# A change to a kernel

A Trainium2 kernel in raw Bass. Each change is traced through the code before it is run; then its result is given, and at the end why.

## The inputs

From the reference program:

~~~python
kernel_name = 'mk_decoder_preln_d1_seqx_r8_5bb291'
~~~

The reference program's inputs, by name, type and shape:

~~~text
x: float32 [8, 256, 128]
ctx_1024: float32 [8, 256, 128]
L0_attn_norm_w: float32 [128]
L0_attn_Wq: float32 [128, 1024]
L0_attn_Wkv: float32 [128, 2048]
L0_attn_Wout: float32 [1024, 128]
L0_attn_Wg: float32 [128, 16]
L0_ffn_Wg: float32 [128, 12]
L0_ffn_Wup: float32 [12, 128, 512]
L0_ffn_bup: float32 [12, 512]
L0_ffn_Wdown: float32 [12, 512, 128]
L0_ffn_bdown: float32 [12, 128]
~~~

## The kernel

This version passes the check below. Parts that the changes do not touch are left out, as marked.

~~~python
from contextlib import ExitStack
import numpy as np
import concourse.bass as bass
from concourse import mybir
F32 = mybir.dt.float32
F32R = mybir.dt.float32r
BF16 = mybir.dt.bfloat16
I32 = mybir.dt.int32
ALU = mybir.AluOpType
ACT = mybir.ActivationFunctionType
AX = mybir.AxisListType
P = 128
B, S, D = 8, 256, 128
T = S // P
NT = B * T
H, DH = 16, 64
PAIRS = H // 2
VW = DH + 1
BLOCKS = 3
RH, RD = 16, 8
HALF = RH * RD * RD // 2
E, HID, TOPK = 12, 512, 3
HC = HID // P
N = B * S
SLOTS = 256
HALVES = SLOTS // P
TILES = (N * TOPK + E * (SLOTS - 1)) // SLOTS
DEPTH = 6
AHEAD = 4
GROUPS = -(-TILES // DEPTH)
TILES = GROUPS * DEPTH
CAP = N + SLOTS
PAD = S + SLOTS
ROWS = E * CAP + SLOTS
ROW = D + 1
SKIP = 1 << 20
FOUT = 4
SCALE = DH ** -0.5
NEG = -3.0e38
FOUND = 3.0e38
LN_EPS = 1e-5
RMS_EPS = float(np.finfo(np.float32).eps)
MAGIC = float(0x5F3759DF)
MAX8 = 8
LGW = E + MAX8
def retention_tables():
# ... lines 47 to 54 left out
    sign = np.tile([-1.0, 1.0], half)
# ... lines 56 to 61 left out
def bc(ap, dim, n):
    shape = list(ap.shape)
    return ap.unsqueeze(dim).broadcast_to(shape[:dim] + [n] + shape[dim:])
def decoder(nc, x, ctx, norm_w, wq, wkv, wout, wg, f_wg, f_wup, f_bup, f_wdown, f_bdown, tables, out):
    with ExitStack() as stack:
        def sb(name, shape, dt=F32):
            return stack.enter_context(nc.sbuf_tensor(name, shape, dt))
        def bank(name):
            return stack.enter_context(nc.psum_tensor(name, [P, 512], F32))
        def sem(name):
            return stack.enter_context(nc.semaphore(name))
# ... lines 73 to 202 left out
        xb = bank("xb")
# ... lines 204 to 215 left out
        pe_S, pe_T, pe_PV, pe_OT, pe_Z, pe_XT, pe_G, pe_V, pe_OUT, pe_RET, pe_XN, pe_LG = (
            sem(n) for n in ("pe_S", "pe_T", "pe_PV", "pe_OT", "pe_Z", "pe_XT", "pe_G", "pe_V", "pe_OUT",
                             "pe_RET", "pe_XN", "pe_LG"))
        v_nm, v_split, v_xlo, v_z, v_norm, v_V, v_x1, v_x2, v_xn2, v_ret, v_xc3, v_xn3, v_lg, v_dl, v_cw, v_xrn, v_chain = (
            sem(n) for n in ("v_nm", "v_split", "v_xlo", "v_z", "v_norm", "v_V", "v_x1", "v_x2", "v_xn2", "v_ret", "v_xc3", "v_xn3",
                             "v_lg", "v_dl", "v_cw", "v_xrn", "v_chain"))
        a_P, a_z, a_hi_wv, a_PT, a_oT, a_V, a_xT, a_xN, a_ge, a_xn3T, a_el = (
            sem(n) for n in ("a_P", "a_z", "a_hi_wv", "a_PT", "a_oT", "a_V", "a_xT", "a_xN", "a_ge", "a_xn3T", "a_el"))
        p_kv, p_q, p_sum, p_ret, p_pack, p_keep, p_cell, p_chain = (
            sem(n) for n in ("p_kv", "p_q", "p_sum", "p_ret", "p_pack", "p_keep", "p_cell", "p_chain"))
        pe_CNT, v_hit, v_filled, v_slot, v_pad, v_plan, v_fin = (sem(n) for n in ("pe_CNT", "v_hit", "v_filled", "v_slot", "v_pad", "v_plan", "v_fin"))
        f_T, f_xg, f_up, f_gelu, f_dn, f_y, f_out = (
            sem(n) for n in ("f_T", "f_xg", "f_up", "f_gelu", "f_dn", "f_y", "f_out"))
        xs = nc.dram_tensor("tokens_by_expert", (ROWS, ROW), F32, kind="Internal").ap()
        ys = nc.dram_tensor("results_by_token", (TOPK * N, D), F32, kind="Internal").ap()
        def at(b, per, k):
            if isinstance(b, tuple):
                return b[0] * per + (b[1] * per + k)
            return b * per + k
        def wait(eng, s, value):
            if not isinstance(value, int) or value > 0:
                eng.wait_ge(s, value)
        def back(b):
            return (b[0], b[1] - 1) if isinstance(b, tuple) else b - 1
        def after(b):
            return (b[0], b[1] + 1) if isinstance(b, tuple) else b + 1
        def tile_of(b, t):
            return (b[0] * T + (b[1] * T + t)) if isinstance(b, tuple) else b * T + t
        def lagged(cur, prev, s, lag):
            b = cur if s >= lag else prev
            if b is None:
                return None
            return b, (s - lag) % PAIRS
        block = stack.enter_context(nc.Block())
        @block.sync
        def _(sp):
# ... lines 252 to 271 left out
            def load(g):
                for u in range(DEPTH):
                    t = (g[0] * DEPTH + (g[1] * DEPTH + u)) if isinstance(g, tuple) else g * DEPTH + u
                    wait(sp, f_y, at(back(g), DEPTH, u + 1) if g != 0 else 0)
                    r = sp.value_load(plan[0:1, 0, bass.ds(t, 1)], min_val=0, max_val=E * CAP)
                    e = sp.value_load(plan[0:1, 1, bass.ds(t, 1)], min_val=0, max_val=E - 1)
                    sp.dma_start(wup_sb[:, u, :], f_wup[bass.ds(e, 1)].rearrange("a p n -> p (a n)")).then_inc(ld_e[u], 16)
                    sp.dma_start(wdn_sb[:, u, :, :], dn_v[bass.ds(e, 1)].rearrange("a p c d -> p (a c) d")).then_inc(ld_e[u], 16)
                    if g == 0 and u == 0:
                        sp.wait_ge(dispatched, (1 + B * T * TOPK) * 16)
                    sp.dma_start(xg[:, u, :, :], xs[bass.ds(r, SLOTS), :].rearrange("(a p) w -> p a w", p=P)).then_inc(ld_e[u], 16)
# ... lines 283 to 299 left out
        def _(pool):
# ... lines 301 to 328 left out
            LINKS = 3 + 1 + 3
            BASE = 6
            def rotate(b, link0, src, dst, which):
                c, s = tab[:, 2 * which], tab[:, 2 * which + 1]
                def pairs(a):
                    return a.rearrange("p t (n two) -> p t n two", two=2)
                pool.tensor_tensor(kq1[:, :, :], src[:, :, :], c, ALU.mult).then_inc(p_chain, 1)
                for a, o in ((0, 1), (1, 0)):
                    pool.tensor_tensor(pairs(kq2[:, :, :])[:, :, :, a], pairs(src[:, :, :])[:, :, :, o],
                                       pairs(s)[:, :, :, a], ALU.mult).then_inc(p_chain, 1)
                pool.wait_ge(p_chain, at(b, LINKS, BASE + link0 + 3))
                return pool.tensor_tensor(dst[:, :, :], kq1[:, :, :], kq2[:, :, :], ALU.add)
            def outer(b):
                pool.wait_ge(ld_ctx, at(b, 16, 16))
                wait(pool, pe_RET, at(b, 4, 0))
                rotate(b, 0, ctx_b, kt, 1).then_inc(p_chain, 1)
                pool.wait_ge(p_chain, at(b, LINKS, BASE + 4))
                for t in range(T):
                    k = kt[:, t, :].rearrange("p (h d) -> p h d", h=RH)
                    v = ctx_b[:, t, :].rearrange("p (h e) -> p h e", h=RH)
                    o = kv[:, t, :, :].rearrange("p a (h d e) -> p (a h) d e", d=RD, e=RD)
                    ins = pool.tensor_tensor(o, bc(k, 3, RD), bc(v, 2, RD), ALU.mult)
                ins.then_inc(p_kv, 1)
            def retained(b):
                for t in range(T):
                    for half in range(2):
                        pool.wait_ge(v_ret, at(b, 4, 2 * t + half + 1))
                        n = 2 * (2 * t + half)
                        q4, q2 = sum4[:, :, :], sum2[:, :, :]
                        pr = prod[:, half, :].rearrange("p (n d) -> p n d", d=RD)
                        pool.tensor_tensor(q4, pr[:, :, 0:4], pr[:, :, 4:8], ALU.add).then_inc(p_sum, 1)
                        pool.wait_ge(p_sum, at(b, 8, n + 1))
                        pool.tensor_tensor(q2, q4[:, :, 0:2], q4[:, :, 2:4], ALU.add).then_inc(p_sum, 1)
                        pool.wait_ge(p_sum, at(b, 8, n + 2))
                        pool.tensor_tensor(ret[:, t, half * 64:(half + 1) * 64], q2[:, :, 0], q2[:, :, 1], ALU.add).then_inc(p_ret, 1)
            def queries(b):
                pool.wait_ge(v_xn2, at(b, 1, 1))
                rotate(b, 4, xn2, qt, 0).then_inc(p_q, 1)
            def carry(n):
                return pool.tensor_tensor(spare_p[:, n:n + 1], tri[:, 0:1], tri[:, 0:1], ALU.mult)
            def pack(b):
                pool.wait_ge(v_xn3, at(b, 1, 1))
                wait(pool, dispatched, at(b, 16 * T * TOPK, 16))
                carry(0)
                for t in range(T):
                    ins = pool.tensor_copy(packed[:, t, :, 0:D], bc(xn3[:, t, :], 1, TOPK))
                ins.then_inc(p_pack, 1)
            def dispatch(b):
                if b == B - 1:
                    pool.wait_ge(padded, E * 16)
                pool.wait_ge(v_slot, at(b, 1, 1))
                pool.wait_ge(p_pack, at(b, 1, 1))
                carry(1)
                for t in range(T):
                    for k in range(TOPK):
                        pool.indirect_dma_start(
                            out=xs, out_offset=bass.IndirectOffsetOnAxis(ap=slot_i[:, t, k:k + 1], axis=0),
                            in_=packed[:, t, k, :], in_offset=None).then_inc(dispatched, 16)
            def keep(b):
                pool.wait_ge(v_x2, at(b, 1, 1))
                carry(2)
                pool.tensor_copy(x_all[:, bass.ds(tile_of(b, 0), T), :], x2b[:, :, :]).then_inc(p_keep, 1)
# ... lines 391 to 403 left out
            def send(g):
                for u in range(DEPTH):
                    pool.wait_ge(p_cell, at(g, DEPTH, u + 1))
                    pool.wait_ge(f_y, at(g, DEPTH, u + 1))
                    carry(3).then_inc(p_cell, 1)
                    for a in range(HALVES):
                        pool.indirect_dma_start(
                            out=ys, out_offset=bass.IndirectOffsetOnAxis(ap=row_i[:, u, a:a + 1], axis=0),
                            in_=y_sb[:, u, a, :], in_offset=None,
                            bounds_check=TOPK * N - 1, oob_is_err=False).then_inc(scattered[u], 16)
            with pool.Fori(0, GROUPS) as i:
                send((i, 0))
        @block.scalar
        def _(act):
            def wT_out(s):
                act.wait_ge(pw_T, s + 1)
                act.activation(wT[:, s % 2, :, :].rearrange("p a d -> p (a d)"), tb[s % 2][:, 0:2 * P], ACT.Copy).then_inc(aw_T, 1)
            wT_out(0)
            for s in range(PAIRS):
                if s + 1 < PAIRS:
                    wT_out(s + 1)
                act.wait_ge(pw_A, s + 1)
                for h in range(2):
                    act.activation(a_sb[:, 2 * s + h, :], pair_bank[s % 2][h][:, 0:P], ACT.Copy)
                    ins = act.activation(a_hi[:, 2 * s + h, :], pair_bank[s % 2][h][:, 0:P], ACT.Copy)
                ins.then_inc(aw_A, 1)
            act.wait_ge(pw_A, PAIRS + 1)
            act.activation(bup_sb[:, :, :].rearrange("p e c -> p (e c)"), s0[:, 0:E * HC], ACT.Copy).then_inc(aw_A, 1)
            act.wait_ge(ld_w, 32)
            act.activation(wv_hi[:, :], wkv_sb[:, H * DH:], ACT.Copy).then_inc(a_hi_wv, 1)
            act.wait_ge(ld_c, 48)
            def xT_out(b):
                act.wait_ge(pe_XT, at(b, 1, 1))
                act.activation(xN[:, :], zb[:, S:2 * S], ACT.Copy, scale=normw_sb[:, 0:1])
                act.activation(xN_hi[:, :], zb[:, S:2 * S], ACT.Copy, scale=normw_sb[:, 0:1]).then_inc(a_xN, 1)
            def next_x(b):
                act.wait_ge(v_xlo, at(b, 1, 1))
                if b != 0:
                    act.wait_ge(pe_S, at(back(b), PAIRS, PAIRS))
                act.activation(xT_hi[:, :], xN_hi[:, :], ACT.Copy)
                act.activation(xT_lo[:, :], xN_lo[:, :], ACT.Copy).then_inc(a_xT, 1)
            def z_out(b, s):
                act.wait_ge(pe_Z, at(b, PAIRS, s + 1))
                act.activation(z_hi[:, :, :].rearrange("p h j -> p (h j)"), zb[:, :], ACT.Copy).then_inc(a_z, 1)
            def probs(b, s):
                act.wait_ge(v_nm, at(b, PAIRS, s + 1))
                w = s % 2
                for h in range(2):
                    act.activation(p_sb[:, w, h, 0:P], s0[:, h * P:(h + 1) * P], ACT.Exp,
                                   bias=nmx[:, w, 0, h:h + 1], scale=SCALE)
                    ins = act.activation(p_sb[:, w, h, P:3 * P], s1[w][:, h * S:(h + 1) * S], ACT.Exp,
                                         bias=nmx[:, w, 1, h:h + 1], scale=SCALE)
                ins.then_inc(a_P, 1)
            def pT_out(b, s):
                act.wait_ge(pe_T, at(b, PAIRS, s + 1))
                for h in range(2):
                    ins = act.activation(pT[:, s % 2, h, :], tb[h][:, 0:BLOCKS * P], ACT.Copy)
                ins.then_inc(a_PT, 1)
            def oT_out(b, s):
                act.wait_ge(pe_OT, at(b, PAIRS, s + 1))
                act.activation(oT[:, s, :, :].rearrange("p t i -> p (t i)"), zb[:, 0:S], ACT.Copy).then_inc(a_oT, 1)
            def v_out(b, n, src, t, half):
                act.wait_ge(pe_V, at(b, 4, n))
                act.activation(v_sb[:, t, half * 8:half * 8 + 8, 0:DH], src[:, :].rearrange("p (h d) -> p h d", h=8), ACT.Copy).then_inc(a_V, 1)
            def step(cur, prev, nxt, s):
                if cur is not None and s + 1 < PAIRS:
                    z_out(cur, s + 1)
                elif cur is not None and nxt is not None:
                    z_out(nxt, 0)
                if prev is not None and s == 7:
                    act.wait_ge(pe_XN, at(prev, 1, 1))
                    act.activation(xn3T[:, :], xb[:, 0:S], ACT.Copy).then_inc(a_xn3T, 1)
                if (w := lagged(cur, prev, s, 1)) and (cur is not None or s < 1):
                    pT_out(*w)
                if cur is not None:
                    if s == 7 and nxt is not None:
                        next_x(nxt)
                    if s == 1:
                        act.wait_ge(pe_G, at(cur, 1, 1))
                        act.activation(gexp[:, :, :].rearrange("p t h -> p (t h)"), xb[:, 32:32 + T * H], ACT.Exp, scale=-1.0).then_inc(a_ge, 1)
                    probs(cur, s)
                if (w := lagged(cur, prev, s, 3)) and (cur is not None or s < 3):
                    oT_out(*w)
                if s == 3 and nxt is not None:
                    xT_out(nxt)
                if cur is not None:
                    if s == 1:
                        v_out(cur, 1, xb, 0, 0)
                        v_out(cur, 4, tb[1], 1, 0)
                if prev is not None:
                    if s == 7:
                        act.wait_ge(v_dl, at(prev, 1, 1))
                        act.activation(el[:, :, :], dl[:, :, :], ACT.Exp).then_inc(a_el, 1)
            xT_out(0)
            z_out(0, 0)
            next_x(0)
            for s in range(PAIRS):
                step(0, None, 1, s)
            with act.Fori(0, B - 2) as i:
                for s in range(PAIRS):
                    step((i, 1), (i, 0), (i, 2), s)
            for s in range(PAIRS):
                step(B - 1, B - 2, None, s)
            for s in range(PAIRS):
                step(None, B - 1, None, s)
            def gelu(g, u):
                act.wait_ge(ld_b[u], at(g, 32, 32))
                for j in range(2):
                    act.wait_ge(f_up, at(g, 2 * DEPTH, 2 * u + j + 1))
                    for m in range(2):
                        n = 2 * j + m
                        ins = act.activation(hT[:, u % 2, n, :], (s1, tb)[u % 2][j][:, m * SLOTS:(m + 1) * SLOTS],
                                             ACT.Gelu, bias=bup_now[:, u, n:n + 1])
                    ins.then_inc(f_gelu, 1)
            def biases(g, u):
                t = (g[0] * DEPTH + (g[1] * DEPTH + u)) if isinstance(g, tuple) else g * DEPTH + u
                if g != 0:
                    act.wait_ge(f_y, at(back(g), DEPTH, u + 1))
                e = act.value_load(plan[0:1, 1, bass.ds(t, 1)], min_val=0, max_val=E - 1)
                act.dma_start(bup_now[:, u, :], bup_sb[:, bass.ds(e, 1), :].rearrange("p a c -> p (a c)")).then_inc(ld_b[u], 16)
                act.dma_start(bdn_now[:, u, :], f_bdown[bass.ds(e, 1), :].broadcast_to([P, D])).then_inc(ld_b[u], 16)
            def tiles(g, last):
                for u in range(DEPTH):
                    gelu(g, u)
                    if u + AHEAD < DEPTH:
                        biases(g, u + AHEAD)
                    elif not last:
                        biases(after(g), u + AHEAD - DEPTH)
            act.wait_ge(v_plan, 1)
            for u in range(AHEAD):
                biases(0, u)
            tiles(0, False)
            with act.Fori(0, GROUPS - 2) as i:
                tiles((i, 1), False)
            tiles(GROUPS - 1, True)
        @block.tensor
        def _(pe):
            pe.wait_ge(consts, 5)
            pe.wait_ge(ld_w, 32)
            def weights_T(s):
                wait(pe, aw_T, s - 1)
                for q, w in ((0, wq_sb), (1, wkv_sb)):
                    ins = pe.transpose(tb[s % 2][:, q * P:(q + 1) * P], w[:, s * P:(s + 1) * P], ident[:, :])
                ins.then_inc(pw_T, 1)
            weights_T(0)
            for s in range(PAIRS):
                if s + 1 < PAIRS:
                    weights_T(s + 1)
                pe.wait_ge(aw_T, s + 1)
# ... lines 553 to 564 left out
            def x_T(b):
                pe.wait_ge(v_xrn, at(b, 1, 1))
                for t in range(T):
                    ins = pe.transpose(zb[:, S + t * P:S + (t + 1) * P], xrn[:, t, :], ident[:, :])
                ins.then_inc(pe_XT, 1)
            def split_product(o, lhs, rhs, last):
                for n, (l, m) in enumerate(((0, 0), (0, 1), (1, 0))):
                    ins = pe.matmul(o, lhs[l], rhs[m], start=(n == 0), stop=(last and n == 2), skip_group_check=True)
                return ins
            def z_of(b, s, turned, nxt):
                wait(pe, a_oT, turned)
                if s == 0:
                    pe.wait_ge(v_xlo, at(b, 1, 1))
                if s == 1:
                    pe.wait_ge(a_xT, at(b, 1, 1))
                if nxt is not None and s == 5:
                    pe.wait_ge(a_xN, at(nxt, 1, 1))
                if b == 0 and s < 2:
                    pe.wait_ge(v_split, s + 1)
                wait(pe, v_z, at(b, PAIRS, s))
                if s == 3:
                    pe.wait_ge(v_V, at(b, 2, 1))
                for h in range(2):
                    ins = split_product(zb[:, h * S:(h + 1) * S], (a_hi[:, 2 * s + h, :], a_lo[:, 2 * s + h, :]),
                                        (xT_hi[:, :], xT_lo[:, :]) if s else (xN_hi[:, :], xN_lo[:, :]), True)
                ins.then_inc(pe_Z, 1)
            def scores(b, s):
                pe.wait_ge(v_z, at(b, PAIRS, s + 1))
                if s == 0:
                    pe.wait_ge(a_xT, at(b, 1, 1))
                wait(pe, a_P, at(b, PAIRS, s - 1))
                w = s % 2
                s1v = s1[w][:, :].rearrange("p (h j) -> p h j", h=2)
                s0v = s0[:, 0:S].rearrange("p (h j) -> p h j", h=2)
                split_product(s1v, (xT_hi[:, P:2 * P], xT_lo[:, P:2 * P]), (z_hi[:, :, :], z_lo[:, :, :]), False)
                pe.matmul(s1v[:, :, P:2 * P], ident16[:, :], mask16[:, :, :], start=False, stop=True, skip_group_check=True)
                wait(pe, a_P, at(b, PAIRS, s))
                split_product(s0v, (xT_hi[:, 0:P], xT_lo[:, 0:P]), (z_hi[:, :, 0:P], z_lo[:, :, 0:P]), False)
                pe.matmul(s0v, ident16[:, :], mask16[:, :, :], start=False, stop=True, skip_group_check=True).then_inc(pe_S, 1)
            def turn(b, s):
                pe.wait_ge(a_P, at(b, PAIRS, s + 1))
                wait(pe, a_PT, at(b, PAIRS, s))
                if s == 1:
                    pe.wait_ge(v_V, at(b, 2, 2))
                    pe.wait_ge(a_V, at(b, 2, 2))
                for h in range(2):
                    for k in range(BLOCKS):
                        ins = pe.transpose(tb[h][:, k * P:(k + 1) * P], p_sb[:, s % 2, h, k * P:(k + 1) * P], ident[:, :])
                ins.then_inc(pe_T, 1)
            def weigh(b, s):
                pe.wait_ge(a_PT, at(b, PAIRS, s + 1))
                wait(pe, v_norm, at(b, PAIRS, s))
                if s == 0:
                    pe.wait_ge(v_V, at(b, 2, 2))
                    pe.wait_ge(a_V, at(b, 2, 2))
                for h in range(2):
                    for qt_, blocks in ((0, (0,)), (1, (1, 2))):
                        for n, k in enumerate(blocks):
                            c = (qt_ * 2 + h) * VW
                            ins = pe.matmul(ob[:, c:c + VW], pT[:, s % 2, h, k * P:(k + 1) * P],
                                            v_sb[:, n, 2 * s + h, :], start=(n == 0), stop=(n == len(blocks) - 1))
                ins.then_inc(pe_PV, 1)
            def o_turn(b, s, z_out_of, nxt):
                pe.wait_ge(v_norm, at(b, PAIRS, s + 1))
                wait(pe, v_z, z_out_of)
                wait(pe, a_oT, at(b, PAIRS, s))
                if nxt is not None:
                    x_T(nxt)
                for t in range(T):
                    ins = pe.transpose(zb[:, t * P:(t + 1) * P], o_sb[:, s % 2, t, :], ident[:, :])
                ins.then_inc(pe_OT, 1)
            def gates(b, prev):
                if prev is not None:
                    pe.wait_ge(v_filled, at(prev, 1, 1))
                for t in range(T):
                    ins = pe.matmul(xb[:, 32 + t * H:32 + (t + 1) * H], xN[:, t * P:(t + 1) * P], wg_sb[:, :], start=True, stop=True)
                ins.then_inc(pe_G, 1)
            def values(b, prev):
                pe.wait_ge(a_ge, at(b, 1, 1))
                if b == 0:
                    pe.wait_ge(v_split, 3)
                plan = ((xb, 0, 0), (zb, 1, 1), (tb[0], 0, 1), (tb[1], 1, 0))
                for n, (dst, t, half) in enumerate(plan):
                    if n == 1:
                        pe.wait_ge(v_z, at(b, PAIRS, 3))
                        if prev is not None:
                            pe.wait_ge(a_oT, at(prev, PAIRS, 7))
                    if n == 2:
                        pe.wait_ge(a_PT, at(b, PAIRS, 1))
                    c, k = slice(t * P, (t + 1) * P), slice(half * 512, half * 512 + 512)
                    split_product(dst[:, :], (xT_hi[:, c], xT_lo[:, c]), (wv_hi[:, k], wv_lo[:, k]), True).then_inc(pe_V, 1)
            def project(cur, b, pairs):
                if cur is not None:
                    pe.wait_ge(a_V, at(cur, 2, 1))
                pe.wait_ge(a_oT, at(b, PAIRS, pairs[-1] + 1))
                for t in range(T):
                    for s in pairs:
                        ins = pe.matmul(xb[:, t * P:(t + 1) * P], oT[:, s, t, :], wout_sb[:, s, :],
                                        start=(t == 0 and s == 0), stop=(s == PAIRS - 1), skip_group_check=True)
                return ins
            def state(b, t, half):
                n = 2 * t + half
                if n == 0:
                    pe.wait_ge(v_x1, at(b, 1, 1))
                    pe.wait_ge(p_kv, at(b, 1, 1))
                else:
                    pe.wait_ge(v_ret, at(b, 4, n))
                if t:
                    pe.matmul(xb[:, :], ones[:, :], kv[:, 0, half, :], start=True, stop=False)
                pe.matmul(xb[:, :], tri[:, :], kv[:, t, half, :], start=(t == 0), stop=True).then_inc(pe_RET, 1)
            def ffn_in(b):
                pe.wait_ge(v_xc3, at(b, 1, 1))
                pe.wait_ge(v_ret, at(b, 4, 4))
                for t in range(T):
                    ins = pe.transpose(xb[:, t * P:(t + 1) * P], xc3[:, t, :], ident[:, :])
                ins.then_inc(pe_XN, 1)
            def logits(b):
                pe.wait_ge(a_xn3T, at(b, 1, 1))
                for t in range(T):
                    ins = pe.matmul(xb[:, t * E:(t + 1) * E], xn3T[:, t * P:(t + 1) * P], fwg_sb[:, :], start=True, stop=True)
                ins.then_inc(pe_LG, 1)
            def counts(b):
                pe.wait_ge(v_hit, at(b, 1, 1))
                o = [xb[:, 64 + n * E:64 + (n + 1) * E] for n in range(3)]
                pe.matmul(o[0], tri16[:, :], hit16[:, 0, :], start=True, stop=True)
                pe.matmul(o[1], ones16[:, :], hit16[:, 0, :], start=True, stop=False)
                pe.matmul(o[1], tri16[:, :], hit16[:, 1, :], start=False, stop=True)
                pe.matmul(o[2], ones16[:, :], hit16[:, 0, :], start=True, stop=False)
                pe.matmul(o[2], ones16[:, :], hit16[:, 1, :], start=False, stop=True).then_inc(pe_CNT, 1)
            def step(cur, prev, nxt, s):
                if cur is not None:
                    scores(cur, s)
                if prev is not None:
                    if s == 3:
                        project(cur, prev, [PAIRS - 1]).then_inc(pe_OUT, 1)
                    if s in (4, 5):
                        state(prev, s - 4, 0)
                done = at(prev, PAIRS, PAIRS + s - 3) if s < 4 and prev is not None else at(cur, PAIRS, s - 3) if cur is not None else 0
                z_seen = 0 if prev is None else at(prev, PAIRS, PAIRS)
                if cur is not None and s + 1 < PAIRS:
                    z_of(cur, s + 1, done, nxt)
                    z_seen = at(cur, PAIRS, s + 2)
                elif cur is not None:
                    z_seen = at(cur, PAIRS, PAIRS)
                    if nxt is not None:
                        z_of(nxt, 0, done, None)
                        z_seen = at(nxt, PAIRS, 1)
                if cur is not None and s == 1:
                    gates(cur, prev)
                if prev is not None and s == 7:
                    ffn_in(prev)
                if (w := lagged(cur, prev, s, 1)) and (cur is not None or s < 1):
                    turn(*w)
                if prev is not None and s == 2:
                    project(cur, prev, list(range(PAIRS - 1)))
                if prev is not None and s == 7:
                    logits(prev)
                if (w := lagged(cur, prev, s, 2)) and (cur is not None or s < 2):
                    weigh(*w)
                if (w := lagged(cur, prev, s, 3)) and (cur is not None or s < 3):
                    o_turn(*w, z_seen, nxt if s == 3 else None)
                if cur is not None:
                    if s == 1:
                        values(cur, prev)
                if prev is not None:
                    if s in (4, 5):
                        state(prev, s - 4, 1)
                    if s == 7:
                        counts(prev)
            x_T(0)
            z_of(0, 0, 0, None)
            for s in range(PAIRS):
                step(0, None, 1, s)
            with pe.Fori(0, B - 2) as i:
                for s in range(PAIRS):
                    step((i, 1), (i, 0), (i, 2), s)
            for s in range(PAIRS):
                step(B - 1, B - 2, None, s)
            for s in range(PAIRS):
                step(None, B - 1, None, s)
            def turn_tokens(g, u):
                pe.wait_ge(ld_e[u], at(g, 16 * 3, 16 * 3))
                wait(pe, f_xg, at(g, DEPTH, u - 1))
                for a in range(HALVES):
                    ins = pe.transpose((xb, s0)[u % 2][:, a * P:(a + 1) * P], xg[:, u, a, 0:D], ident[:, :])
                ins.then_inc(f_T, 1)
            def up(g, u):
                pe.wait_ge(f_xg, at(g, DEPTH, u + 1))
                wait(pe, f_gelu, at(g, 2 * DEPTH, 2 * (u - 1)))
                for n in range(HC):
                    ins = pe.matmul((s1, tb)[u % 2][n // 2][:, (n % 2) * SLOTS:(n % 2 + 1) * SLOTS],
                                    wup_sb[:, u, n * P:(n + 1) * P], xgT[:, u % 2, :], start=True, stop=True)
                    if n % 2:
                        ins.then_inc(f_up, 1)
            def down(g, u):
                pe.wait_ge(f_gelu, at(g, 2 * DEPTH, 2 * (u + 1)))
                wait(pe, f_y, at(g, DEPTH, u - 1))
                for a in range(HALVES):
                    for n in range(HC):
                        ins = pe.matmul((zb, ob)[u % 2][:, a * D:(a + 1) * D], hT[:, u % 2, n, a * P:(a + 1) * P],
                                        wdn_sb[:, u, n, :], start=(n == 0), stop=(n == HC - 1))
                ins.then_inc(f_dn, 1)
            def tiles(g, first, last):
                for u in range(DEPTH):
                    if u < DEPTH - 1:
                        turn_tokens(g, u + 1)
                    elif not last:
                        turn_tokens(after(g), 0)
                    up(g, u)
                    if u:
                        down(g, u - 1)
                    elif not first:
                        down(back(g), DEPTH - 1)
            turn_tokens(0, 0)
            tiles(0, True, False)
            with pe.Fori(0, GROUPS - 2) as i:
                tiles((i, 1), False, False)
            tiles(GROUPS - 1, False, True)
            down(GROUPS - 1, DEPTH - 1)
        @block.vector
        def _(dve):
            dve.memset(ones[:, :], 1.0).then_inc(consts_v, 1)
            dve.memset(v_sb[:, :, :, DH:VW], 1.0).then_inc(consts_v, 1)
            dve.memset(lg[:, :, E:LGW], NEG).then_inc(consts_v, 1)
            dve.memset(pick[:, :, TOPK:MAX8], NEG).then_inc(consts_v, 1)
            dve.memset(ones16[:, :], 1.0).then_inc(consts_v, 1)
            dve.wait_ge(tables_ready, 7)
            dve.tensor_copy(filled[:, :], region[:, :]).then_inc(v_filled, 1)
            def rsqrt(link, out_, val, n):
                y, a, t = nwy[:, 0:n], nwa[:, 0:n], nwt[:, 0:n]
                link(dve.tensor_single_scalar(t.bitcast(I32), val.bitcast(I32), 1, ALU.logical_shift_right))
                link(dve.tensor_scalar(y.bitcast(I32), t.bitcast(I32), -1.0, MAGIC, ALU.mult, ALU.add))
                for k in range(3):
                    link(dve.scalar_tensor_tensor(a, y, -0.5, y, ALU.mult, ALU.mult))
                    link(dve.scalar_tensor_tensor(t, a, 1.0, val, ALU.mult, ALU.mult))
                    link(dve.scalar_tensor_tensor(y if k < 2 else out_, t, 1.5, y, ALU.add, ALU.mult))
            n1 = [0]
            def link1(ins):
                n1[0] += 1
                ins.then_inc(stat1, 1)
                dve.wait_ge(stat1, n1[0])
            dve.wait_ge(ld_x, 16)
            for n in range(NT):
                ins = dve.bn_stats(st6[:, n, :], x_all[:, n, :])
            link1(ins)
            for n in range(NT):
                ins = dve.bn_aggr(mv[:, n, :], st6[:, n, :])
            link1(ins)
            link1(dve.tensor_scalar(r_ln[:, :], mv[:, :, 1], LN_EPS, None, ALU.add))
            rsqrt(link1, r_ln[:, :], r_ln[:, :], NT)
            link1(dve.tensor_tensor(ms[:, :], r_ln[:, :], r_ln[:, :], ALU.mult))
# ... lines 816 to 819 left out
            CHAIN = 66
            sent = [0]
            def chain(i=None):
                def link(ins, carry=False):
                    sent[0] += 1
                    ins.then_inc(v_chain, 1)
                    dve.wait_ge(v_chain, sent[0] if i is None else i * CHAIN + sent[0])
                    if carry:
                        dve.memset(spare[:, :], 0.0)
                return link
            def norm_in(b):
                wait(dve, pe_XT, at(b, 1, 0))
                for t in range(T):
                    n = tile_of(b, t)
                    ins = dve.tensor_scalar(xrn[:, t, :], x_all[:, bass.ds(n, 1), :].rearrange("p a d -> p (a d)"),
                                            mv[:, bass.ds(n, 1), 0], rs1[:, bass.ds(n, 1)], ALU.subtract, ALU.mult)
                ins.then_inc(v_xrn, 1)
            def maxima(b, s, link):
                dve.wait_ge(pe_S, at(b, PAIRS, s + 1))
                w = s % 2
                dve.tensor_reduce(mx[:, w, 0, :], s0[:, 0:S].rearrange("p (h j) -> p h j", h=2), AX.X, ALU.max)
                link(dve.tensor_reduce(mx[:, w, 1, :], s1[w][:, :].rearrange("p (h j) -> p h j", h=2), AX.X, ALU.max))
                dve.tensor_scalar(nmx[:, w, :, :], mx[:, w, :, :], -SCALE, None, ALU.mult).then_inc(v_nm, 1)
            def x_low(b):
                dve.wait_ge(a_xN, at(b, 1, 1))
                dve.tensor_tensor(xN_lo[:, :], xN[:, :], xN_hi[:, :], ALU.subtract).then_inc(v_xlo, 1)
            def z_low(b, s):
                dve.wait_ge(a_z, at(b, PAIRS, s + 1))
                dve.tensor_tensor(z_lo[:, :, :].rearrange("p h j -> p (h j)"), zb[:, :], z_hi[:, :, :].rearrange("p h j -> p (h j)"),
                                  ALU.subtract).then_inc(v_z, 1)
            def normalise(b, s, link):
                if s == 0:
                    dve.wait_ge(a_ge, at(b, 1, 1))
                    link(dve.tensor_scalar(gate1[:, :, :], gexp[:, :, :], 1.0, None, ALU.add))
                    link(dve.reciprocal(gate[:, :, :], gate1[:, :, :]))
                dve.wait_ge(pe_PV, at(b, PAIRS, s + 1))
                o = ob[:, 0:4 * VW].rearrange("p (t h v) -> p t h v", t=T, h=2)
                link(dve.reciprocal(rr[:, :, :], o[:, :, :, DH]))
                link(dve.tensor_tensor(rg[:, :, :], rr[:, :, :], gate[:, :, 2 * s:2 * s + 2], ALU.mult))
                dve.tensor_tensor(o_sb[:, s % 2, :, :].rearrange("p t (h v) -> p t h v", h=2), o[:, :, :, 0:DH],
                                  bc(rg[:, :, :], 3, DH), ALU.mult).then_inc(v_norm, 1)
            def v_out(b, n, src, t, half):
                dve.wait_ge(pe_V, at(b, 4, n))
                dve.tensor_copy(v_sb[:, t, half * 8:half * 8 + 8, 0:DH], src[:, :].rearrange("p (h d) -> p h d", h=8)).then_inc(v_V, 1)
            def centre(link, src, dst):
                for t in range(T):
                    ins = dve.bn_stats(bst[:, t, :], src[:, t, :])
                link(ins, carry=True)
                for t in range(T):
                    ins = dve.bn_aggr(bmv[:, t, :], bst[:, t, :])
                link(ins)
                for t in range(T):
                    ins = dve.tensor_scalar(dst[:, t, :], src[:, t, :], bmv[:, t, 0:1], None, ALU.subtract)
                return ins
            def deviation(link, dst):
                link(dve.tensor_scalar(dst[:, :], bmv[:, :, 1], LN_EPS, None, ALU.add))
                rsqrt(link, dst[:, :], dst[:, :], T)
            def first_residual(b, link):
                dve.wait_ge(pe_OUT, at(b, 1, 1))
                ins = dve.tensor_tensor(x1b[:, :, :], x_all[:, bass.ds(tile_of(b, 0), T), :],
                                        xb[:, 0:S].rearrange("p (t d) -> p t d", t=T), ALU.add)
                ins.then_inc(v_x1, 1)
                dve.wait_ge(v_x1, at(b, 1, 1))
                centre(link, x1b, xn2).then_inc(v_xn2, 1)
            def read_state(b, t, half):
                n = 2 * t + half
                dve.wait_ge(pe_RET, at(b, 4, n + 1))
                if n == 0:
                    dve.wait_ge(p_q, at(b, 1, 1))
                if n >= 2:
                    dve.wait_ge(p_ret, at(b, 4, n - 1))
                q = qt[:, t, half * 64:(half + 1) * 64].rearrange("p (h d) -> p h d", h=8)
                dve.tensor_tensor(prod[:, half, :].rearrange("p (h e d) -> p h e d", h=8, e=RD),
                                  xb[:, :].rearrange("p (h d e) -> p h e d", h=8, d=RD),
                                  bc(q, 2, RD), ALU.mult).then_inc(v_ret, 1)
            def second_residual(b, link):
                dve.wait_ge(p_ret, at(b, 4, 4))
                for t in range(T):
                    ins = dve.scalar_tensor_tensor(x2b[:, t, :], ret[:, t, :], brs[:, t:t + 1], x1b[:, t, :], ALU.mult, ALU.add)
                ins.then_inc(v_x2, 1)
                dve.wait_ge(v_x2, at(b, 1, 1))
                centre(link, x2b, xc3).then_inc(v_xc3, 1)
            def scale_third():
                for t in range(T):
                    ins = dve.tensor_scalar(xn3[:, t, :], xc3[:, t, :], brs3[:, t:t + 1], None, ALU.mult)
                ins.then_inc(v_xn3, 1)
            def route_a(b, link):
                dve.wait_ge(pe_LG, at(b, 1, 1))
                dve.tensor_tensor(lg[:, :, 0:E], xb[:, 0:T * E].rearrange("p (t e) -> p t e", t=T),
                                  bc(brs3[:, :], 2, E), ALU.mult).then_inc(v_lg, 1)
                dve.wait_ge(consts_v, 4)
                dve.wait_ge(v_lg, at(b, 1, 1))
                for t in range(T):
                    ins = dve.max(top[:, t, :], lg[:, t, :])
                link(ins)
                dve.tensor_tensor(dl[:, :, :], lg[:, :, 0:E], bc(top[:, :, 0], 2, E), ALU.subtract).then_inc(v_dl, 1)
                link(dve.tensor_copy(pick[:, :, 0:TOPK], top[:, :, 0:TOPK]), carry=True)
                for t in range(T):
                    ins = dve.match_replace(rep[:, t, :], pick[:, t, :], lg[:, t, :], FOUND)
                link(ins)
                dve.tensor_single_scalar(hit16[:, :, :], rep[:, :, 0:E], FOUND, ALU.is_equal).then_inc(v_hit, 1)
                link(dve.tensor_single_scalar(hit[:, :, :], rep[:, :, 0:E], FOUND, ALU.is_equal))
            def route_b(b, link):
                dve.wait_ge(a_el, at(b, 1, 1))
                link(dve.tensor_tensor(hw[:, :, :], hit[:, :, :], el[:, :, :], ALU.mult))
                link(dve.tensor_reduce(es[:, :], hw[:, :, :], AX.X, ALU.add))
                link(dve.reciprocal(er[:, :], es[:, :]))
                dve.tensor_tensor(cwb[:, :, :], hw[:, :, :], bc(er[:, :], 2, E), ALU.mult)
                dve.wait_ge(pe_CNT, at(b, 1, 1))
                link(dve.tensor_tensor(place[:, :, :], xb[:, 64:64 + T * E].rearrange("p (t e) -> p t e", t=T),
                                       bc(filled[:, :], 1, T), ALU.add))
                dve.tensor_tensor(slot1[:, :, :], place[:, :, :], hit[:, :, :], ALU.mult)
                dve.tensor_tensor(filled[:, :], filled[:, :], xb[:, 64 + T * E:64 + 3 * E], ALU.add).then_inc(v_filled, 1)
            def route_c(b, link):
                dve.wait_ge(v_filled, at(b, 1, 2))
                dve.memset(spare[:, :], 0.0)
                for t in range(T):
                    ins = dve.max(last3[:, t, :], slot1[:, t, :])
                wait(dve, dispatched, at(b, 16 * T * TOPK, 16))
                link(ins)
                dve.tensor_scalar(slot_i[:, :, :], last3[:, :, 0:TOPK], -1.0, None, ALU.add)
                link(dve.tensor_tensor(same[:, :, :, :], bc(slot1[:, :, :], 2, TOPK), bc(last3[:, :, 0:TOPK], 3, E), ALU.is_equal))
                dve.tensor_copy(packed[:, :, :, D].bitcast(I32), result_row[:, :, :]).then_inc(v_slot, 1)
                link(dve.tensor_tensor(samew[:, :, :, :], same[:, :, :, :], bc(cwb[:, :, :], 2, TOPK), ALU.mult))
                dve.tensor_scalar(result_row[:, :, :], result_row[:, :, :], float(S), None, ALU.add)
                link(dve.tensor_reduce(w3_all[:, bass.ds(tile_of(b, 0), T), :], samew[:, :, :, :], AX.X, ALU.add))
            def step(cur, prev, nxt, older, s, link):
                if cur is not None:
                    maxima(cur, s, link)
                    if s + 1 < PAIRS:
                        z_low(cur, s + 1)
                    elif nxt is not None:
                        z_low(nxt, 0)
                    if s == 4 and nxt is not None:
                        x_low(nxt)
                if older is not None and s == 0:
                    route_b(older, link)
                if prev is not None:
                    if s in (4, 5):
                        read_state(prev, s - 4, 0)
                    if s == 6:
                        second_residual(prev, link)
                    if s == 7:
                        deviation(link, brs3)
                        route_a(prev, link)
                if (cur is not None or prev is not None) and (w := lagged(cur, prev, s, 2)) and (cur is not None or s < 2):
                    normalise(*w, link)
                if cur is not None and s == 1:
                    v_out(cur, 2, zb, 1, 1)
                    v_out(cur, 3, tb[0], 0, 1)
                if prev is not None:
                    if s == 3:
                        first_residual(prev, link)
                    if s in (4, 5):
                        read_state(prev, s - 4, 1)
                    if s == 4:
                        deviation(link, brs)
                    if s == 7:
                        scale_third()
                if older is not None and s == 1:
                    route_c(older, link)
            def batch(cur, prev, nxt, link):
                for s in range(2, PAIRS):
                    step(cur, prev, nxt, None, s, link)
                    if s == 2 and nxt is not None:
                        norm_in(nxt)
                for s in range(2):
                    step(nxt, cur, None, prev, s, link)
            norm_in(0)
            dve.wait_ge(aw_A, 1)
            dve.tensor_tensor(a_lo[:, 0:2, :], a_sb[:, 0:2, :], a_hi[:, 0:2, :], ALU.subtract).then_inc(v_split, 1)
            x_low(0)
            dve.wait_ge(aw_A, PAIRS)
            dve.tensor_tensor(a_lo[:, 2:H, :], a_sb[:, 2:H, :], a_hi[:, 2:H, :], ALU.subtract).then_inc(v_split, 1)
            z_low(0, 0)
            dve.wait_ge(a_hi_wv, 1)
            dve.tensor_tensor(wv_lo[:, :], wkv_sb[:, H * DH:], wv_hi[:, :], ALU.subtract).then_inc(v_split, 1)
            step(0, None, None, None, 0, chain())
            step(0, None, None, None, 1, chain())
            batch(0, None, 1, chain())
            with dve.Fori(0, B - 2) as i:
                before = sent[0]
                batch((i, 1), (i, 0), (i, 2), chain(i))
                assert sent[0] - before == CHAIN, sent[0] - before
            sent[0] += (B - 3) * CHAIN
            batch(B - 1, B - 2, None, chain())
            dve.wait_ge(v_filled, B)
            dve.tensor_copy(pad_row[:, :], filled[:, :]).then_inc(v_pad, 1)
            batch(None, B - 1, None, chain())
            fin = [0]
            def linkp(ins):
                fin[0] += 1
                ins.then_inc(v_fin, 1)
                dve.wait_ge(v_fin, fin[0])
            linkp(dve.tensor_tensor(count[:, :], filled[:, :], region[:, :], ALU.subtract))
            M = N // SLOTS
            linkp(dve.tensor_tensor(more[:, :, :], bc(count[:, :], 2, M), bc(steps256[:, :], 1, E), ALU.is_gt))
            linkp(dve.tensor_reduce(tiles_of[:, :], more[:, :, :], AX.X, ALU.add))
            linkp(dve.tensor_tensor(uptot[:, :, :], upto[:, :, :], bc(tiles_of[:, :], 1, E), ALU.mult))
            linkp(dve.tensor_reduce(ends[:, :], uptot[:, :, :], AX.X, ALU.add))
            linkp(dve.tensor_tensor(past[:, :, :], bc(ends[:, :], 1, TILES), bc(tau[:, :], 2, E), ALU.is_le))
            linkp(dve.tensor_tensor(pastn[:, :, :], past[:, :, :], bc(ends[:, :], 1, TILES), ALU.mult))
            dve.tensor_reduce(eid[:, :], past[:, :, :], AX.X, ALU.add)
            linkp(dve.tensor_reduce(begun[:, :], pastn[:, :, :], AX.X, ALU.max))
            dve.tensor_scalar(plan[:, 1, :], eid[:, :], float(E - 1), None, ALU.min)
            linkp(dve.tensor_tensor(off[:, :], tau[:, :], begun[:, :], ALU.subtract))
            linkp(dve.tensor_scalar(off[:, :], off[:, :], float(SLOTS), None, ALU.mult))
            linkp(dve.scalar_tensor_tensor(row_f[:, :], eid[:, :], float(CAP), off[:, :], ALU.mult, ALU.add))
            dve.tensor_scalar(plan[:, 0, :], row_f[:, :], float(E * CAP), None, ALU.min).then_inc(v_plan, 1)
            def tokens(g, u):
                dve.wait_ge(f_T, at(g, DEPTH, u + 1))
                dve.tensor_copy(xgT[:, u % 2, :], (xb, s0)[u % 2][:, 0:SLOTS]).then_inc(f_xg, 1)
                if g != 0:
                    dve.wait_ge(scattered[u], at(g, 16 * HALVES, 0))
                dve.tensor_copy(row_i[:, u, :], xg[:, u, :, D].bitcast(I32))
            def results(g, u):
                dve.wait_ge(f_dn, at(g, DEPTH, u + 1))
                dve.tensor_tensor(y_sb[:, u, :, :], (zb, ob)[u % 2][:, 0:HALVES * D].rearrange("p (a d) -> p a d", a=HALVES),
                                  bc(bdn_now[:, u, :], 1, HALVES), ALU.add).then_inc(f_y, 1)
            def tiles(g, first, last):
                for u in range(DEPTH):
                    if u < DEPTH - 1:
                        tokens(g, u + 1)
                    elif not last:
                        tokens(after(g), 0)
                    if u:
                        results(g, u - 1)
                    elif not first:
                        results(back(g), DEPTH - 1)
# ... lines 1049 to 1064 left out
_INS = ['x', 'ctx_1024', 'L0_attn_norm_w', 'L0_attn_Wq', 'L0_attn_Wkv', 'L0_attn_Wout', 'L0_attn_Wg', 'L0_ffn_Wg',
        'L0_ffn_Wup', 'L0_ffn_bup', 'L0_ffn_Wdown', 'L0_ffn_bdown']
def kernel(**inputs):
# ... lines 1068 to 1074 left out
    for name, a in arrays.items():
        args.append(nc.dram_tensor(name, a.shape, mybir.dt.from_np(a.dtype), kind="ExternalInput").ap())
    args.append(nc.dram_tensor("out_0", (B, S, D), F32, kind="ExternalOutput").ap())
# ... lines 1078 to 1081 left out
~~~

## The check

Each version is built for the chip and then run in the instruction-level simulator with its race detector on. The run must end, and the outputs must be finite and agree with the reference within bounds. A version can fail by a data race, a semaphore race, a deadlock, NaN or inf, wrong values, a read of memory that it has not written, or a refusal by the build. The simulator fills memory that was never written with NaN and refuses most reads of bytes that still belong to an earlier tile.

## Change 1, to the kernel above

~~~diff
--- before.py
+++ after.py
@@ -478,7 +478,7 @@
                 if cur is not None:
                     if s == 7 and nxt is not None:
                         next_x(nxt)
-                    if s == 1:
+                    if s == 0:
                         act.wait_ge(pe_G, at(cur, 1, 1))
                         act.activation(gexp[:, :, :].rearrange("p t h -> p (t h)"), xb[:, 32:32 + T * H], ACT.Exp, scale=-1.0).then_inc(a_ge, 1)
                     probs(cur, s)
@@ -633,14 +633,16 @@
                 for t in range(T):
                     ins = pe.transpose(zb[:, t * P:(t + 1) * P], o_sb[:, s % 2, t, :], ident[:, :])
                 ins.then_inc(pe_OT, 1)
-            def gates(b, prev):
-                if prev is not None:
-                    pe.wait_ge(v_filled, at(prev, 1, 1))
+            def gates(b, older):
+                if older is not None:
+                    pe.wait_ge(v_lg, at(older, 1, 1))
                 for t in range(T):
                     ins = pe.matmul(xb[:, 32 + t * H:32 + (t + 1) * H], xN[:, t * P:(t + 1) * P], wg_sb[:, :], start=True, stop=True)
                 ins.then_inc(pe_G, 1)
             def values(b, prev):
                 pe.wait_ge(a_ge, at(b, 1, 1))
+                if prev is not None:
+                    pe.wait_ge(v_filled, at(prev, 1, 1))
                 if b == 0:
                     pe.wait_ge(v_split, 3)
                 plan = ((xb, 0, 0), (zb, 1, 1), (tb[0], 0, 1), (tb[1], 1, 0))
@@ -656,6 +658,8 @@
             def project(cur, b, pairs):
                 if cur is not None:
                     pe.wait_ge(a_V, at(cur, 2, 1))
+                else:
+                    pe.wait_ge(v_filled, at(b, 1, 1))
                 pe.wait_ge(a_oT, at(b, PAIRS, pairs[-1] + 1))
                 for t in range(T):
                     for s in pairs:
@@ -683,15 +687,17 @@
                 for t in range(T):
                     ins = pe.matmul(xb[:, t * E:(t + 1) * E], xn3T[:, t * P:(t + 1) * P], fwg_sb[:, :], start=True, stop=True)
                 ins.then_inc(pe_LG, 1)
-            def counts(b):
+            def counts(cur, b):
                 pe.wait_ge(v_hit, at(b, 1, 1))
+                if cur is not None:
+                    pe.wait_ge(a_ge, at(cur, 1, 1))
                 o = [xb[:, 64 + n * E:64 + (n + 1) * E] for n in range(3)]
                 pe.matmul(o[0], tri16[:, :], hit16[:, 0, :], start=True, stop=True)
                 pe.matmul(o[1], ones16[:, :], hit16[:, 0, :], start=True, stop=False)
                 pe.matmul(o[1], tri16[:, :], hit16[:, 1, :], start=False, stop=True)
                 pe.matmul(o[2], ones16[:, :], hit16[:, 0, :], start=True, stop=False)
                 pe.matmul(o[2], ones16[:, :], hit16[:, 1, :], start=False, stop=True).then_inc(pe_CNT, 1)
-            def step(cur, prev, nxt, s):
+            def step(cur, prev, nxt, older, s):
                 if cur is not None:
                     scores(cur, s)
                 if prev is not None:
@@ -709,8 +715,8 @@
                     if nxt is not None:
                         z_of(nxt, 0, done, None)
                         z_seen = at(nxt, PAIRS, 1)
-                if cur is not None and s == 1:
-                    gates(cur, prev)
+                if cur is not None and s == 0:
+                    gates(cur, older)
                 if prev is not None and s == 7:
                     ffn_in(prev)
                 if (w := lagged(cur, prev, s, 1)) and (cur is not None or s < 1):
@@ -729,19 +735,20 @@
                 if prev is not None:
                     if s in (4, 5):
                         state(prev, s - 4, 1)
-                    if s == 7:
-                        counts(prev)
+                if older is not None:
+                    counts(cur, older)
+            def batch(cur, prev, nxt):
+                for s in range(1, PAIRS):
+                    step(cur, prev, nxt, None, s)
+                step(nxt, cur, None, prev, 0)
             x_T(0)
             z_of(0, 0, 0, None)
-            for s in range(PAIRS):
-                step(0, None, 1, s)
+            step(0, None, 1, None, 0)
+            batch(0, None, 1)
             with pe.Fori(0, B - 2) as i:
-                for s in range(PAIRS):
-                    step((i, 1), (i, 0), (i, 2), s)
-            for s in range(PAIRS):
-                step(B - 1, B - 2, None, s)
-            for s in range(PAIRS):
-                step(None, B - 1, None, s)
+                batch((i, 1), (i, 0), (i, 2))
+            batch(B - 1, B - 2, None)
+            batch(None, B - 1, None)
             def turn_tokens(g, u):
                 pe.wait_ge(ld_e[u], at(g, 16 * 3, 16 * 3))
                 wait(pe, f_xg, at(g, DEPTH, u - 1))
@@ -952,7 +959,7 @@
                         z_low(nxt, 0)
                     if s == 4 and nxt is not None:
                         x_low(nxt)
-                if older is not None and s == 0:
+                if older is not None and s == 1:
                     route_b(older, link)
                 if prev is not None:
                     if s in (4, 5):
~~~

### Trace

1. Hunks in order.
 - ACT `step`: the `gexp` exponential (reads `xb[32:64]`, waits `pe_G`, increments `a_ge`) goes from s == 1 to s == 0.
 - PE `gates(b, older)`: the `v_filled` wait becomes a wait on `v_lg`; it writes `xb[32:64]`.
 - PE `values`: gains a wait `v_filled >= at(prev,1,1)`.
 - PE `project`: with `cur` None, gains the same kind of wait.
 - PE `counts(cur, b)`: gains an `a_ge(cur)` wait; it writes `xb[64:100]`.
 - PE `step`: new argument `older`; gates at s == 0; counts at the end of a step with `older`.
 - PE driver: `batch` runs s = 1..7, then step 0 of the next batch.
 - DVE `step`: `route_b(older)` goes from s == 0 to s == 1.

2. PE trips by hand. `step(0,None,1,None,0)`, then `batch(0,None,1)` runs s = 1..7 of batch 0 and `step(1,0,None,None,0)`. The loop at i = 0 runs (cur, prev, nxt) = (1,0,2) for s = 1..7, then `step(2,1,None,0,0)`, so `counts(2,0)`. At i = 5 it ends with `step(7,6,None,5,0)`. `batch(7,6,None)` ends with `step(None,7,None,6,0)`, so `counts(None,6)`. `batch(None,7,None)` ends with `step(None,None,None,7,0)`: `lagged` returns None for each lag, `done` and `z_seen` are 0, and only `counts(None,7)` runs. Eight counts, eight gates, each batch once and in order.

3. Does passing `nxt=None` at s = 0 lose work? `nxt` matters in `z_of` only for its s == 5 (step 4), in `o_turn` at s == 3, and in the s + 1 == PAIRS branch (step 7). All of these lie in s = 1..7, where `nxt` is still given. Nothing is lost.

4. gates against earlier users of `xb`. For cur = 2, older = 0, the previous use is `ffn_in(0)` (ACT read it; `logits` waits `a_xn3T`), then `logits(0)` into columns 0:24. DVE reads these in the instruction that does `.then_inc(v_lg, 1)`. gates waits `v_lg >= at(0,1,1)` = 1, so that read is complete and no DVE access meets the bank. For cur = 1 there is no `older`: the last user is `values(0)`, read by ACT `v_out`. `turn(0,1)` at PE step 2 already waited `a_V >= 2`. Closed.

5. gates(0) is earlier than before. Could ACT still be reading a set-up bank that is `xb`? The `pair_bank` definition is left out. `z_of(0,1)` precedes gates and waits `v_split >= 2`; DVE's second split follows `dve.wait_ge(aw_A, PAIRS)`, so every pair read is over whichever banks they are. `xN` is ready because `z_of(0,0)` waited `v_xlo`, which follows `a_xN`. The wait for the load of `wg_sb` is in lines left out; gates itself never had one. The load waits in view that ACT makes, `ld_w` and `ld_c`, come before `a_xN`, hence before gates at both positions.

6. Can `xN` be overwritten under gates, or `gexp` under its reader? `xN` is rewritten in `xT_out(nxt)` after `pe_XT`, which PE issues at step 3, after gates. `gexp(cur)` is read by DVE `normalise(cur,0)` at step 2. The next write waits `pe_G(cur+1)`. For cur + 1 = 1 gates follows `scores(1,0)`, which waits `v_z` from `z_low(1,0)` at DVE step 7 of batch 0, after the linked read of `gexp`. Later trips have the same path. Closed.

7. counts against the bank. It waits `v_hit(older)`, after `v_lg`, and `a_ge(cur)`, so ACT has finished reading `xb[32:64]` before PE writes columns 64:100. With `cur` None no gates is pending. Does `start=True` harm another group? The Trainium skill's PSUM page says it clears written bits over the bank and not data. gates and logits are complete groups already read. Within counts, o[1] and o[2] each open and close before the next group starts, so no open sum is cut.

8. counts against the next `xb` writer. DVE `route_b(older)` waits `pe_CNT`, reads `xb[64:88]` into `place` under a link and then reads the last 12 columns in the instruction that increments `v_filled`. `values(2, 1)` waits `at(1,1,1)` = 2: one initial increment from copying `region`, plus `route_b(0)`. That is exactly the read wanted. For cur = 7, value 7 covers `route_b(5)`. For cur = 1, value 1 is the initial copy, and no counts exist yet. In the drain, `project(None,7,...)` waits 8, which includes `route_b(6)`. Off by one does not occur.

9. hit16, hit and el. `hit16` is read by `counts(older)` one step later than before; `route_a` rewrites it at DVE step 7 of batch cur, after `route_b` waited `pe_CNT`. `el` is rewritten by ACT at that step 7 after `v_dl`, which follows `route_b`'s linked read. `hit` stays within DVE order and links.

10. Deadlock at step 0 of cur = 2. PE: scores(2,0), z_of(2,1), gates (needs `v_lg(0)` from DVE step 7, whose `pe_LG` PE issued at step 7), turn(1,7), weigh(1,6), o_turn(1,5), counts. ACT: z_out(2,1), pT_out(1,7) needs turn(1,7), then `pe_G`, then `a_ge`, then probs. Every PE item that ACT needs precedes counts. DVE step 0: maxima, z_low(2,1), normalise(1,6) after weigh(1,6), also before counts. No cycle.

11. Deadlock at step 1. PE: scores(2,1), z_of(2,2), turn(2,0), weigh(1,7), o_turn(1,6), values. DVE: maxima(2,1), z_low(2,2), then `route_b(0)` needing `pe_CNT` from PE step 0 and `a_el(0)` from ACT's earlier step 7. weigh(1,7) needs `v_norm` through normalise(1,6), which is DVE step 0; o_turn(1,6) needs the same and z_low(2,2), which precedes route_b. So PE reaches values and `v_filled` arrives. normalise(1,7) follows route_b and needs weigh(1,7), already issued.

12. Drain. PE `step(None,7,None,6,0)` issues counts(None,6) after weigh(7,6) and o_turn(7,5). DVE s = 1 does route_b(6), giving `v_filled` = 8; PE's project at s = 2 then passes. `dve.wait_ge(v_filled, B)` comes after that batch and is met. At the end PE issues counts(None,7) while DVE reaches route_b(7) at s = 1 with `cur` and `prev` None; `v_filled` becomes 9 and route_c waits at(7,1,2) = 9. `turn_tokens(0,0)` writes `xb` only after `ld_e[0]`, whose load waits for dispatches following route_c(7).

13. Chain count. route_b keeps its four links and stays in the same `batch` call, so the `CHAIN` of 66 holds. `slot1` has no increment of its own, but route_c waits the later `v_filled` on the in-order engine; `cwb` precedes the linked `place`. Shapes and operands are unchanged, PE and ACT touch PSUM legally, and each of `v_lg`, `a_ge`, `v_filled` has one incrementing engine.

14. Weighing. No unordered access, cycle or lost count was found. The riskiest new access is `gates` writing `xb` while the previous routing is unfinished; `pe.wait_ge(v_lg, at(older, 1, 1))` closes it, and `values`' wait on `v_filled` closes the later overwrite. What remains is the unseen lines around the weight loads. The forecast is a pass.

Verdict before the run: it passes the check (chance of passing: 90 in 100).

### Result

The version passed the check.

## Why change 1 passed

A near version failed with a data race:

~~~text
PsumBankConflict: PSUM bank conflict (core 0): PE WRITE(xb) and the earlier DVE READ(xb) both use PSUM bank 7, partitions 0-31, and nothing orders them: the earlier instruction is DVE instruction #1071 and engine PE is only synchronized with DVE instructions through #1064.
Prior Instruction I-4563 : DVE TensorTensor out=[dt.float32@filled_set:[[12, 128], [1, 12]]] in=[dt.float32@filled_set:[[12, 128], [1, 12]], dt.float32@xb_set+88:[[512, 128], [1, 12]]] op=AluOpType.add  update:S[v_filled]++1
[cut]
~~~

From that version to this one:

~~~diff
--- before.py
+++ after.py
@@ -659,4 +659,6 @@
                 if cur is not None:
                     pe.wait_ge(a_V, at(cur, 2, 1))
+                else:
+                    pe.wait_ge(v_filled, at(b, 1, 1))
                 pe.wait_ge(a_oT, at(b, PAIRS, pairs[-1] + 1))
                 for t in range(T):
~~~

The weakest place is the drain, where `project(None, 7, ...)` at s == 2 writes `xb` after `route_b(6)` has read the counts there.

In the kernel before the change no explicit wait was needed. `route_b(6)` ran at s == 0, before `normalise(7, 6)` on the same engine. `project` waits `a_oT` for seven pairs, and that leads back through `oT_out(7, 6)` and `o_turn(7, 6)` to the `v_norm` of `normalise(7, 6)`.

Now `route_b(6)` runs at s == 1, after `normalise(7, 6)`, so that path no longer covers its read. With `cur` None there is no `values` either, whose `v_filled` wait PE itself makes at s == 1, ahead of `project`, in the other trips. The line that holds the order is `pe.wait_ge(v_filled, at(b, 1, 1))`, value 8: one initial copy plus `route_b(0)` to `route_b(6)`.

The near version lacks only that line. Its message names the DVE add reading `xb_set+88`, which is column 64 + 2·12, and updating `v_filled`: the last read of `route_b`. PE was synchronized only through #1064, the read is #1071. The PE instruction is cut, but the one wait that differs stands directly ahead of the writes of `project` with `cur` None, and adding it removed the fault, so that `project` is the writer. The seven instructions from #1065 to #1071 match the seven of `route_b`, which puts #1064 at the end of `normalise(7, 6)`. The deciding rule is the PSUM page's bank rule, which the message applies: a PE write and a DVE read of one bank must be ordered.

The trace in hindsight. Step 8, repeated in step 12, decided it: "`project(None,7,...)` waits 8, which includes `route_b(6)`". Recounted, 1 + 7 = 8, and `at(7, 1, 1)` is 8. The trace did not show why the added wait became necessary, namely that `route_b` moved behind `normalise(7, 6)`; and step 14 ranked `gates` as the riskiest access, while the near run failed on the drain's `project`. Step 5 rested partly on left-out lines for the load of `wg_sb`; the simulator's pass settles that doubt for the check only, not for the chip.

To carry over. When a read of a shared PSUM bank moves later in one engine's order, recheck each later writer of that bank whose wait covered the read only through a neighbouring instruction, and include the drain trips where other waits fall away.
